# A change to a kernel

A Trainium2 kernel in raw Bass. Each change is traced through the code before it is run; then its result is given, and at the end why.

## The inputs

The reference program's inputs, by name, type and shape:

~~~text
L0_attn_x: float32 [8, 512, 128]
L0_attn_norm_w: float32 [128]
L0_attn_in_proj_w: float32 [772, 128]
L0_attn_conv_w: float32 [256, 1, 4]
L0_attn_conv_b: float32 [256]
L0_attn_A_log: float32 [4]
L0_attn_D: float32 [4]
L0_attn_dt_bias: float32 [4]
L0_attn_out_proj_w: float32 [128, 256]
L0_ffn_Wg: float32 [8, 128]
L0_ffn_W1: float32 [8, 512, 128]
L0_ffn_b1: float32 [8, 512]
L0_ffn_Wo: float32 [128, 256]
L0_ffn_bo: float32 [128]
L1_attn_ln_w: float32 [128]
L1_attn_ln_b: float32 [128]
L1_attn_Wh: float32 [128, 512]
L1_attn_bh: float32 [512]
L1_attn_Wqk: float32 [128, 128]
L1_attn_bqk: float32 [128]
L1_attn_qk_w: float32 [4, 128]
L1_attn_qk_b: float32 [4, 128]
L1_attn_rel_table: float32 [32]
L1_attn_Wout: float32 [256, 128]
L1_attn_bout: float32 [128]
L1_ffn_w_gate: int32 [384, 128]
L1_ffn_w_up: int32 [384, 128]
L1_ffn_w_down: int32 [128, 384]
~~~

## The kernel

This version passes the check below. Parts that the changes do not touch are left out, as marked.

~~~python
import concourse.bass as bass
from concourse import mybir
from contextlib import ExitStack
ALU = mybir.AluOpType
ACT = mybir.ActivationFunctionType
AX = mybir.AxisListType
F32 = mybir.dt.float32
F32R = mybir.dt.float32r
BF16 = mybir.dt.bfloat16
I32 = mybir.dt.int32
U32 = mybir.dt.uint32
P = 128
SEQS, TOK = 8, 512
CH = TOK // P
NT = SEQS * CH
HEADS, HD = 4, 64
INNER = HEADS * HD
EXPERTS, HID = 8, 256
# ... lines 19 to 24 left out
GCAP = tuple(n * TOK for n in GSEQS)
GTILES = tuple(2 * n // P + EXPERTS - 1 for n in GCAP)
GFIRST = (0, GTILES[0])
SLOTS = sum(GTILES)
# ... lines 29 to 37 left out
def build(nc, x_in, vectors, rows, in_wT, W1T, b1, squares, W4, b4, Wff, out):
    ctx = ExitStack()
    with ctx:
# ... lines 41 to 98 left out
        z_cols, near, before = w_in[:, 0:TOK], w_in[:, TOK:TOK + P], w_in[:, TOK + P:TOK + 2 * P]
# ... lines 100 to 138 left out
        g_rows = [nc.dram_tensor(f"g_rows{g}", [GTILES[g] * P, HID], F32, kind="Internal").ap() for g in range(2)]
# ... lines 140 to 144 left out
        NC = NT * HEADS
        dt_t, ecum_t, etail_t, dec_t = (sb(n, [P, SEQS, CH, HEADS]) for n in ("dt_t", "ecum_t", "etail_t", "dec_t"))
        expA = sb("expA", [P, HEADS])
        parts = sb("parts", [P, NT, P], BF16)
# ... lines 149 to 241 left out
        slotT_made, slot_hi, slot_lo, h_made, tanh_made, g_made = (
# ... lines 243 to 253 left out
            return slice(c * P, (c + 1) * P)
        NEARLY, NLOADS = 4, 4
        DCREDIT = 3
        RES_AT = {}
        for i in range(SEQS):
            RES_AT[1, i] = i
        for i in range(3):
            RES_AT[2, i] = SEQS + i
        for i in range(SEQS):
            if i + 3 < SEQS:
                RES_AT[2, i + 3] = len(RES_AT)
            if i > 0:
                RES_AT[3, i - 1] = len(RES_AT)
        RES_AT[3, SEQS - 1] = len(RES_AT)
        for i in range(SEQS):
            RES_AT[4, i] = 3 * SEQS + i
        HI_AT = {0: 0, 2: SEQS, 3: 2 * SEQS}
        PROJ_AT = {0: 0, 2: 1, 3: 2, 1: 3, 4: 4}
        QUADS = [(g, q) for g in range(2) for q in range((GTILES[g] + 3) // 4)]
        def quad_tiles(g, q):
            return range(4 * q, min(4 * q + 4, GTILES[g]))
        def quad_loads(n):
            return 16 * sum(len(quad_tiles(*QUADS[m])) for m in range(n % AHEAD, n + 1, AHEAD))
        def quad_end(n):
            g, q = QUADS[n]
            return GFIRST[g] + quad_tiles(g, q)[-1] + 1
        PAIRS = (max(GTILES) + 1) // 2
        def ring(g, j):
            return 2 * PAIRS * g + j
        def group(i):
            return 0 if i < SPLIT else 1
        def gseqs(g):
            return slice(g * SPLIT, SPLIT + g * (SEQS - SPLIT))
        def gate_at(step):
            return [(i, step - CH * (i + 1)) for i in range(SEQS)]
        def partsT_bank(b):
            return (bank(6)[0:HALF, 0:3 * P // 2], bank(7)[0:HALF, INNER:INNER + 3 * P // 2])[b].bitcast(BF16)
        def cum_own(b):
            return (bank(4)[:, 0:HALF], bank(7)[:, INNER:INNER + HALF])[b]
        def cum_all(b):
            return (bank(4)[:, HALF:2 * HALF], bank(7)[:, INNER + HALF:INNER + 2 * HALF])[b]
        def resB_done(engine, i):
            if i < 3:
                engine.wait_ge(resB_tile, (i + 1) * CH)
            else:
                engine.wait_ge(resB_made, i - 2)
        def z_ring(stage, i):
# ... lines 301 to 309 stand in the diff
        FIRST_Z = (2, 5)
        MOE_BANKS = (2, 7)
# ... lines 312 to 318 stand in the diff
                sp.dma_start(X[:].rearrange("p (j two) c d -> p j (two c) d", two=2)[:, j],
                             x_pairs[j].rearrange("(c p) d -> p c d", p=P)).then_inc(x_loaded, 16)
            def w1_pair(j):
                sp.dma_start(w1.rearrange("p (j two) n -> p j two n", two=2)[:, j],
                             w1_pairs[j].rearrange("e p n -> p e n")).then_inc(w1_loaded, 16)
            x_pairs = x_in.rearrange("(j two) t d -> j (two t) d", two=2)
            w1_pairs = W1T.rearrange("(j two) p n -> j two p n", two=2)
            def next_x(j):
                sp.wait_ge(x_loaded, 16 * j)
                x_pair(j)
            def next_w1(j):
                sp.wait_ge(w1_loaded, 16 * j)
                w1_pair(j)
            x_pair(0)
            for dst, src in ((columns[:], vectors), (w_in[:], in_wT), (shared[:], rows.to_broadcast([P, 296])),
                             (b1r, b1.rearrange("o (e n) -> (o e) n", e=EXPERTS))):
                sp.dma_start(dst, src).then_inc(early_loaded, 16)
            w1_pair(0)
            next_x(1)
            next_w1(1)
            next_x(2)
            for dst, src in ((out_weights[:], squares.rearrange("k p n -> p k n")), (w4[:], W4), (b4r[:], b4),
                             (wffn_i, Wff)):
                sp.dma_start(dst, src).then_inc(weights_loaded, 16)
            next_w1(2)
            next_x(3)
            next_w1(3)
            sp.wait_ge(shifted_made, 2 + len(set(BUCKETS[16:])))
            sp.dma_start(scratch.rearrange("(p n) -> p n", n=65), shifted[:]).then_inc(rel_written, 16)
            sp.wait_ge(rel_written, 16)
            sp.wait_ge(fillers, 1)
            for g in range(P // GROUP):
                sp.dma_start(near[GROUP * g:GROUP * (g + 1), GROUP * g:GROUP * (g + 1)],
                             scratch[0:GROUP * 64].rearrange("(p n) -> p n", n=64)[:, 0:GROUP])\
                  .then_inc(rel_loaded, 16)
            def decay_rows(b):
                half = slice(b * HALF * 3 * P, (b + 1) * HALF * 3 * P)
                sp.wait_ge(parts_made, 6 * b + 6)
                sp.dma_start(parts_scratch[half].rearrange("(p q n) -> p q n", q=3, n=P), cpartsT[b])\
                  .then_inc(parts_written[b], 16)
                sp.wait_ge(parts_written[b], 16)
                sp.dma_start(parts[0:3 * HEADS, b * NT // 2:(b + 1) * NT // 2, :],
                             parts_scratch[half].rearrange("(t r n) -> r t n", r=3 * HEADS, n=P)).then_inc(rows_moved[b], 16)
            decay_rows(0)
            for g in range(2):
                for first in range(0, GROWS[g], CLEAR):
                    sp.dma_start(z_rows[g][first:first + CLEAR, :].rearrange("(p r) d -> p r d", p=P),
# ... lines 366 to 384 left out
            def store_pair(g, j, many):
                r = ring(g, j)
                sp.wait_ge(g_made, GFIRST[g] + j + many)
# ... lines 388 to 392 left out
            for n, (g, q) in enumerate(QUADS):
                for j in quad_tiles(g, q):
                    if j % 2 == 1 or j == GTILES[g] - 1:
                        store_pair(g, j - j % 2, 1 + j % 2)
                    if j == min(4 * q + 2, GTILES[g] - 1) and n + AHEAD < len(QUADS):
# ... lines 398 to 409 left out
        def _(pool):
# ... lines 411 to 433 left out
            def power(stage, i):
                n = stage * SEQS + i
                k = 2 if stage == 2 else 1
                pool.wait_ge(zvar_made, n - SEQS + 1)
                pool.wait_ge(z_made, n * CH)
                pool.tensor_tensor(rstds[:, 0:k], vars_t[:, 0:k], mhalf[:, 0:k], ALU.pow).then_inc(zpow_made, 1)
            def res_power(stage, i):
                pool.wait_ge(rvar_made, RES_AT[stage, i] + 1)
                pool.tensor_tensor(rtemp[:, 0] if stage == 2 else res_rstd[:, i], rvar[:], mhalf[:, 0], ALU.pow)\
                    .then_inc(rpow_made, 1)
            def scatter(i, c):
                if c == 0 and i in (0, SPLIT):
                    pool.wait_ge(cleared[group(i)], 16 * (GROWS[group(i)] // CLEAR))
                pool.wait_ge(dest_made, i + 1)
                pool.wait_ge(z_made, (SEQS + i) * CH + c + 1)
                for k in range(2):
                    pool.indirect_dma_start(z_rows[group(i)], bass.IndirectOffsetOnAxis(ap=dest[:, i, k, c:c + 1], axis=0),
                                            Zr[i % 4][:, c], None).then_inc(scattered[i % 4], 16)
            def gather(t):
                i, c = divmod(t, CH)
                if t in (0, SPLIT * CH):
                    pool.wait_ge(back_made, group(i) + 1)
                    for k in range(4):
                        pool.wait_ge(slot_stored[k], 16 * (PAIRS // 4) * (group(i) + 1))
                if t >= CH:
                    pool.wait_ge(acc_made, t - CH + 1)
                for k in range(2):
                    pool.indirect_dma_start(got[:, c, k], None, g_rows[group(i)],
                                            bass.IndirectOffsetOnAxis(ap=back[:, i, k, c:c + 1], axis=0))\
                        .then_inc(gathered[c], 16)
            def gate(step, place):
                for i, at in gate_at(step):
                    if place == 0 and at == 2:
                        res_power(1, i)
                    if place == 0 and at == 4:
                        power(1, i)
                if place == 1:
                    for i, c in SCATTER_AT.get(step, ()):
                        scatter(i, c)
# ... lines 473 to 523 left out
            def late_dt(part):
# ... lines 525 to 534 left out
                if part == 3:
# ... lines 536 to 540 left out
                    step(pool.tensor_tensor(m[:, 7].rearrange("p (t h) -> p t h", h=HEADS),
                                            dt.rearrange("p (t h) -> p t h", h=HEADS),
                                            expA[:].unsqueeze(1).to_broadcast([P, NT // 2, HEADS]), ALU.mult))
# ... lines 544 to 549 left out
            pool.wait_ge(set_g, 14)
            pool.wait_ge(consts, 13)
            for g in range(P // GROUP):
                pool.memset(before[GROUP * g:GROUP * (g + 1), 0:GROUP * (g + 1)], 0.0).then_inc(fillers, 1)
            pool.wait_ge(fillers, 2 + P // GROUP)
            def convA(i, k):
                if k == 1:
                    pool.wait_ge(tap_made, i * 2 + 2)
                else:
                    pool.wait_ge(conv2_made, i * 3 + k - 1)
                pool.wait_ge(taps_made, i * 3 + k)
                pool.tensor_tensor(u[:, 1, k:], u[:, 1, k:], taps[k - 1][:, 0:TOK - k], ALU.add).then_inc(conv2_made, 1)
            def stepA(i, c, par, first=False, last=False):
                gate(i * CH + c, 0)
                if c + 1 < CH - 1:
                    pool.wait_ge(st_made, i * 3 + c + 1)
                    pool.tensor_tensor(Sd.rearrange("p (h d) -> p h d", h=HEADS),
                                       St.rearrange("p (h d) -> p h d", h=HEADS),
                                       dec_t[:, i, c + 1, :].unsqueeze(2).to_broadcast([P, HEADS, HD]), ALU.mult)\
                        .then_inc(sd_made, 1)
                if c == 1 and not last:
                    convA(i + 1, 1)
                if not (first and c == 0):
                    gateA(i * CH + c - 1, (c + 3) % CH, par if c > 0 else 1 - par)
                if c == 1 and not last:
                    convA(i + 1, 2)
                    convA(i + 1, 3)
                gate(i * CH + c, 1)
                if first:
                    late_dt(c)
            def gateA(t, c, par):
                pool.wait_ge(yf_made, 2 * t + 2)
                pool.wait_ge(gz_made, 2 * (t // CH) + 2)
                pool.tensor_tensor(yf[:, c % 2], yf[:, c % 2], gz[par][:, :, cols(c)], ALU.mult).then_inc(yg_made, 1)
            def stageA(i, par, first=False, last=False):
                for c in range(CH):
                    stepA(i, c, par, first, last)
            for k in range(1, 4):
                convA(0, k)
            stageA(0, 0, first=True)
            pool.wait_ge(rel_loaded, 16 * (P // GROUP))
            pool.affine_select(out=near, in_=near, compare_op=ALU.is_ge, fill=FAR, base=0,
                               pattern=[[1, P]], channel_multiplier=-1).then_inc(fillers, 1)
            stageA(1, 1)
            for n, (lo, w, hi) in enumerate(((w4_lo, w4s, w4_hi), (wff_lo, wff, wff_hi))):
                pool.wait_ge(set_a, n + 3)
                pool.tensor_tensor(lo[:], w[:], hi[:].bitcast(F32), ALU.subtract).then_inc(wlo_made, 1)
# ... lines 597 to 615 stand in the diff
                j = i + 2
                if i + 4 < SEQS:
                    gather((i + 4) * CH)
                    gather((i + 4) * CH + 1)
                power(2 + j // SEQS, j % SEQS)
                if i + 4 < SEQS:
                    gather((i + 4) * CH + 2)
                    gather((i + 4) * CH + 3)
                if i + 3 < SEQS:
                    res_power(2, i + 3)
                if i > 0:
                    res_power(3, i - 1)
                pool.wait_ge(cz_made, (i + 1) * CH)
                pool.tensor_tensor(z1[:], z1[:], bout_rows[:].unsqueeze(1).to_broadcast([P, CH, P]), ALU.add)\
                    .then_inc(czb_made, 1)
            for i in range(SEQS):
                stageC(i)
            power(3, 2)
            res_power(3, SEQS - 1)
            def lastD(i):
                pool.wait_ge(ladd_made, (i + 1) * CH)
                pool.tensor_tensor(X[:, i], X[:, i], last_add, ALU.add).then_inc(x_final, 1)
            def stageD(i, first=0, last=False):
                if not last and first < 2:
                    power(3, i + 2)
                if first < 1:
                    lastD(i - 2)
                if first < 2:
                    res_power(4, i - 1)
            for i in range(SEQS):
                stageD(i, first=max(2 - i, 0), last=i >= SEQS - 2)
            res_power(4, SEQS - 1)
            lastD(SEQS - 2)
        @block.scalar
        def _(act):
            def hi(stage, i, dst, free=None, value=0):
                act.wait_ge(zT_made, HI_AT[stage] + i + 1)
                if free is not None:
                    act.wait_ge(free, value)
                act.activation(dst, bank(5), ACT.Copy).then_inc(hi_made, 1)
            def z(stage, i, tiles=range(CH)):
                n = stage * SEQS + i
                if tiles[0] == 0:
                    act.wait_ge(scale_made, n + 1)
                    if stage == 1:
                        act.wait_ge(zT_made, SEQS)
                        if i > 3:
# ... lines 663 to 681 left out
            def gate(step, place):
                for i, at in gate_at(step):
                    if place == 0 and at in (5, 6):
                        z(1, i, range(2 * at - 10, 2 * at - 8))
                    if place == 0 and at == 7:
                        act.wait_ge(z_cols_T, i + 1)
                        act.wait_ge(logits_made, i)
                        act.activation(z_cols, bank(7), ACT.Copy).then_inc(z_cols_made, 1)
# ... lines 690 to 770 left out
            def stepA(i, c, par, first=False, last=False):
                if c < CH - 1:
                    decayA(i, c + 1)
                gate(i * CH + c, 0)
# ... lines 775 to 801 left out
            siluz(0, 0, 0, None)
            siluz(0, 1, 0, None)
            siluA(0, 0, 0, None)
            bcA(0, 0, 0)
            bcA(0, 1, 0)
            siluA(0, 1, 0, None)
            set_of(ACT.Exp)
            decayA(0, 0)
            dt_exp(1)
            act.wait_ge(weights_loaded, 16 * NLOADS)
            act.activation(out_weights[:, 2:4], out_weights[:, 2:4], ACT.Copy, scale=0.5).then_inc(weights_made, 1)
            stageA(0, 0, first=True)
            act.activation(wffn[:], wffn_i, ACT.Copy).then_inc(weights_made, 1)
            act.wait_ge(set_v, 4)
            act.activation(w4_hi[:], w4s[:], ACT.Copy).then_inc(set_a, 1)
            act.wait_ge(weights_made, 2)
            act.activation(wff_hi[:], wff, ACT.Copy).then_inc(set_a, 1)
            for i in range(1, SEQS):
                stageA(i, i % 2, last=i == SEQS - 1)
            def slot_halves(n):
                act.wait_ge(slotT_made, n + 1)
                if n > 1:
                    act.wait_ge(h_made, quad_end(n - 2))
                act.activation(ZT_hi[n % 2][:], bank(4), ACT.Copy).then_inc(slot_hi, 1)
            def slot_tanh(n):
                act.wait_ge(h_made, n + 1)
                if n >= 4:
                    act.wait_ge(g_made, n - 3)
                act.activation(half_tanh[:, n % 4], bank(H_BANKS[n % 4])[:, HID:2 * HID], ACT.Tanh, scale=0.5).then_inc(tanh_made, 1)
            def accT_copy(t, b):
                act.wait_ge(accT_in_psum, t + 1)
                if t > 1:
                    act.wait_ge(moe_made, t - 1)
                act.activation(accT[:, t % 2], bank(b)[:, 0:HID].rearrange("p (k n) -> p k n", k=2), ACT.Copy)\
                    .then_inc(accT_made, 1)
            def weights_exp(g):
                act.wait_ge(below_made, 2 * (g + 1))
                act.activation(below[:, gseqs(g)], below[:, gseqs(g)], ACT.Exp).then_inc(gate_a, 1)
            slot_halves(0)
            for n, (g, q) in enumerate(QUADS):
                for j in quad_tiles(g, q):
                    if j == 4:
                        weights_exp(g)
                    if g == 0 and 0 < j and j % 2 == 0 and NT + j // 2 - 1 < GATE_END:
                        gate(NT + j // 2 - 1, 0)
                    slot_tanh(GFIRST[g] + j)
                    if j % 4 == 1 and n + 1 < len(QUADS):
# ... lines 849 to 855 stand in the diff
            def siluC(i, par, n):
                act.wait_ge(cproj_made, i * 5 + PROJ_AT[n] + 1)
                if n == 0:
                    act.wait_ge(var_made, i * 4)
                    act.activation(qkf[:], bank(2), ACT.Silu).then_inc(cact_made, 1)
                elif n in (1, 4):
                    k = 1 if n == 1 else 0
                    if not isinstance(i, int) or i > 0:
                        act.wait_ge(o_made, (i - 1) * 2)
                    act.activation(vt[par][:, 2 * k:2 * k + 2, :], bank(3 + k).rearrange("p (c n) -> p c n", c=2),
                                   ACT.Silu).then_inc(cact_made, 1)
                else:
                    if not isinstance(i, int) or i > 0:
                        act.wait_ge(og_made, (i - 1) * 2)
                    act.activation(gt[par][:, n - 2], bank(n - 2), ACT.Silu).then_inc(cact_made, 1)
            def kvC(i, c):
                act.wait_ge(kv_made, i * 3 + c + 1)
                act.wait_ge(o_made, i * 2)
                act.activation(kvs[:, c], bank(3)[:, 0:HID], ACT.Copy, scale=1.0 / GROUP).then_inc(kvs_made, 1)
            def siluD(i, m):
                act.wait_ge(gu_made, i * 3 + m + 1)
                act.wait_ge(hf_made, i * 3 + m + 1)
                act.activation(sg[:, m], bank(GATE_BANKS[m]), ACT.Silu, scale=1.0 / 127).then_inc(sg_made, 1)
            def stageC(i, par, last=False):
                moe = i + 3 < SEQS
                t = (i + 3) * CH
                act.wait_ge(lkT_made, i + 1)
                act.wait_ge(kv_made, i * 3)
                act.activation(lkt[:].rearrange("p c d -> p (c d)"), bank(2), ACT.Copy).then_inc(lkt_made, 1)
                j = i + 1
                hi(2 + j // SEQS, j % SEQS, ZT_hi[j % 2][:], cproj_made, 5 * max(j - 1, 0))
                if moe:
                    accT_copy(t, 0)
                    accT_copy(t + 1, 1)
                kvC(i, 0)
                if moe:
                    accT_copy(t + 2, 0)
                if not last:
                    siluC(i + 1, 1 - par, 0)
                if last:
                    siluD(0, 0)
                kvC(i, 1)
                if moe:
                    accT_copy(t + 3, 1)
                if not last:
                    siluC(i + 1, 1 - par, 2)
                if last:
# ... lines 903 to 952 left out
        def _(dve):
# ... lines 954 to 957 left out
            def stats(stage, i):
                bn_stats(stage, i)
                bn_aggr(stage, i)
# ... lines 961 to 976 left out
            def bn_stats(stage, i):
                n = stage * SEQS + i
                dve.wait_ge(mv_made, n * CH)
                if stage > 0:
                    dve.wait_ge(x_new, n - SEQS + 1)
                for c in range(CH):
                    dve.bn_stats(stats_t[:, c], X[:, i, c]).then_inc(stats_made, 1)
            def bn_aggr(stage, i):
                n = stage * SEQS + i
                dve.wait_ge(stats_made, (n + 1) * CH)
                dve.wait_ge(scale_made, n)
                for c in range(CH):
                    dve.bn_aggr(mv[:, c], stats_t[:, c]).then_inc(mv_made, 1)
                if stage > 0:
                    dve.wait_ge(mv_made, (n + 1) * CH)
                    dve.wait_ge(zpow_made, n - SEQS)
                    ins = dve.tensor_scalar(vars_t[:, 0], mv[:, :, 1], LN_EPS, None, ALU.add)
                    if stage == 2:
                        ins = dve.tensor_scalar(vars_t[:, 1], mv[:, :, 1], 1.0 + LN_EPS, LN_EPS * LN_EPS, ALU.mult, ALU.add)
                    ins.then_inc(zvar_made, 1)
            def x_add(stage, i):
                n = RES_AT[stage, i]
                dve.wait_ge(rpow_made, n + 1)
                if stage == 2:
                    ln_op(dve.tensor_tensor(res_rstd[:, i], rtemp[:, 0], weight[:, i], ALU.mult))
                    dve.wait_ge(ln_step, steps_ln[0])
                for c in range(CH):
                    ins = dve.scalar_tensor_tensor(X[:, i, c], RES[:, i, c], res_rstd[:, i, c:c + 1], X[:, i, c],
                                                   ALU.mult, ALU.add)
                ins.then_inc(x_new, 1)
                constant(stage, i)
# ... lines 1008 to 1020 left out
            def rstats(stage, i):
                rbn_stats(stage, i)
                rbn_aggr(stage, i)
            def rbn_stats(stage, i):
                n = RES_AT[stage, i]
                dve.wait_ge(rmv_made, n * CH)
                if stage == 1:
                    dve.wait_ge(resA_made, (i + 1) * CH)
                elif stage == 2:
                    resB_done(dve, i)
                elif stage == 3:
                    dve.wait_ge(resC_made, i + 1)
                else:
                    dve.wait_ge(resD_made, i + 1)
                for c in range(CH):
                    dve.bn_stats(rstats_t[:, c], RES[:, i, c]).then_inc(rstats_made, 1)
            def rbn_aggr(stage, i):
                n = RES_AT[stage, i]
                dve.wait_ge(rstats_made, (n + 1) * CH)
                dve.wait_ge(rpow_made, n)
                for c in range(CH):
                    dve.bn_aggr(rmv[:, c], rstats_t[:, c]).then_inc(rmv_made, 1)
                dve.wait_ge(rmv_made, (n + 1) * CH)
                ln_op(dve.tensor_copy(means[:, stage - 1, i], rmv[:, :, 0]))
                if stage == 2:
                    ln_op(dve.tensor_tensor(wsquare[:, i], weight[:, i], weight[:, i], ALU.mult))
                    dve.wait_ge(ln_step, steps_ln[0])
                    ln_op(dve.tensor_tensor(wsquare[:, i], wsquare[:, i], rmv[:, :, 1], ALU.mult))
                    dve.wait_ge(ln_step, steps_ln[0])
                    dve.tensor_scalar(rvar[:], wsquare[:, i], LN_EPS, None, ALU.add).then_inc(rvar_made, 1)
                else:
                    dve.tensor_scalar(rvar[:], rmv[:, :, 1], LN_EPS, None, ALU.add).then_inc(rvar_made, 1)
# ... lines 1053 to 1056 left out
            def gate_logits(i, step):
                dve.wait_ge(YT_made, min(step, NT))
                dve.wait_ge(out_made, min(step - 1, NT))
# ... lines 1060 to 1103 left out
            def gate_rows(i, step):
                dve.wait_ge(YT_made, min(step, NT))
                dve.wait_ge(out_made, min(step - 1, NT))
# ... lines 1107 to 1119 left out
            def slot_table(g, part):
                T, done = GTILES[g], g * 15
# ... lines 1122 to 1169 left out
            def gate(step, place):
                for i, at in gate_at(step):
                    if place == 1 and at == 4:
                        scales(1, i)
                    if place == 1 and at == 8:
                        gate_logits(i, step)
                    if place == 2 and at == 8:
                        gate_picks(i)
                    if place == 2 and at == 9:
                        gate_rows(i, step)
                        gate_dests(i)
                    if place == 2 and at in (10, 11, 12) and i + 1 in (SPLIT, SEQS):
                        slot_table(group(i), at - 10)
                    if place == 2 and at == 1:
                        rstats(1, i)
                    if place == 2 and at == 2:
                        x_add(1, i)
                    if place == 2 and at == 3:
                        stats(1, i)
            dve.memset(credit[:, 1:2], 0.0).then_inc(hf_made, DCREDIT)
            def vars0(i):
                bn_aggr(0, i)
# ... lines 1192 to 1206 left out
            cb = lambda a: a.unsqueeze(1).to_broadcast([P, NT // 2, HEADS])
# ... lines 1208 to 1265 left out
            def stage0(i):
                if i + 2 < SEQS:
                    if i % 2 == 0:
                        dve.wait_ge(x_loaded, (i + 4) * 8)
                    bn_stats(0, i + 2)
# ... lines 1271 to 1286 left out
            bn_stats(0, 0)
# ... lines 1288 to 1291 left out
            bn_stats(0, 1)
# ... lines 1293 to 1344 left out
            def residA(t, i, c):
                dve.wait_ge(out_made, t + 1)
                dve.wait_ge(YT_made, min(t + 2, NT))
# ... lines 1348 to 1362 left out
            def stepA(i, c, par, first=False, last=False):
# ... lines 1364 to 1386 left out
                if t == NT - 1:
                    slot_rest(0)
                gate(t, 1)
# ... lines 1390 to 1398 left out
                gate(t, 2)
# ... lines 1400 to 1413 left out
            def slot_gate(n):
                dve.wait_ge(tanh_made, n + 1)
                r = ring(0, n) if n < GTILES[0] else ring(1, n - GTILES[0])
                if r > 7:
                    dve.wait_ge(slot_stored[r // 2 % 4], 16 * (r // 8))
                dve.scalar_tensor_tensor(slot_g[:, r % 8], half_tanh[:, n % 4], 1.0, bank(H_BANKS[n % 4])[:, 0:HID],
                                         ALU.add, ALU.mult).then_inc(g_made, 1)
            def combine(t):
                i, c = divmod(t, CH)
                dve.wait_ge(gathered[c], 32 * (i + 1))
                if t >= CH:
                    dve.wait_ge(accT_in_psum, t - CH + 1)
                dve.scalar_tensor_tensor(acc[:, c], got[:, c, 1], second[:, i, c:c + 1], got[:, c, 0],
                                         ALU.mult, ALU.add).then_inc(acc_made, 1)
            def residB_tile(t):
                i, c = divmod(t, CH)
                dve.wait_ge(moe_made, t + 1)
                ins = dve.scalar_tensor_tensor(RES[:, i, c], bo_rows[:], both[:, i, c:c + 1], bank(MOE_BANKS[t % 2])[:, 0:P],
                                               ALU.mult, ALU.add)
                ins.then_inc(resB_tile, 1)
            def residB(i, b):
                dve.wait_ge(moe_made, (i + 1) * CH)
                for c in range(CH):
                    ins = dve.scalar_tensor_tensor(RES[:, i, c], bo_rows[:], both[:, i, c:c + 1], bank(b)[:, cols(c)],
                                                   ALU.mult, ALU.add)
                ins.then_inc(resB_made, 1)
            residA(NT - 2, SEQS - 1, CH - 2)
            yfA(NT - 1, CH - 1, 1, True)
            slot_gate(0)
            residA(NT - 1, SEQS - 1, CH - 1)
            for n, (g, q) in enumerate(QUADS):
                for j in quad_tiles(g, q):
                    if g == 0 and 0 < j and NT + j // 2 - 1 < GATE_END:
                        if j % 2 == 0:
                            gate(NT + j // 2 - 1, 0)
                            gate(NT + j // 2 - 1, 1)
                        elif j > 2:
                            gate(NT + j // 2 - 1, 2)
                    if j == 3:
                        below_top(g)
                    if j == 6:
                        expert_weights(g)
                    if GFIRST[g] + j > 0:
                        slot_gate(GFIRST[g] + j)
                    if j % 4 == 1 and n + 1 < len(QUADS):
                        slot_rest(n + 1)
                    if g == 1 and j in MOE_AT:
# ... lines 1461 to 1482 stand in the diff
                    dve.wait_ge(o_made, (i - 1) * 2)
                for k in (2, 0, 3, 1):
                    dve.tensor_scalar(qv[par][:, k], qkf[:], qkw[:, k:k + 1], qkb[:, k:k + 1], ALU.mult, ALU.add)\
                       .then_inc(var_made, 1)
            def residC(i):
                dve.wait_ge(czb_made, i + 1)
                dve.wait_ge(cout_made, i + 1)
                dve.tensor_tensor(RES[:, i], z1[:], bank(OUT_BANKS[i]).rearrange("p (c d) -> p c d", c=CH), ALU.add)\
                   .then_inc(resC_made, 1)
            def gatedD(i, m, par):
                dve.wait_ge(sg_made, i * 3 + m + 1)
                dve.scalar_tensor_tensor(hf[par][:, m], bank(UP_BANKS[m]), 1.0 / (127 * 127), sg[:, m],
                                         ALU.mult, ALU.mult).then_inc(hf_made, 1)
            def stageC(i, par, last=False):
                moe = i + 3 < SEQS
                t = (i + 3) * CH
                if moe:
                    combine(t)
                    combine(t + 1)
                quad = at[:, 0].rearrange("p (c i) -> p c i", c=CH)
                lin = at[:, 1].rearrange("p (c i) -> p c i", c=CH)
                dve.wait_ge(s1_made, i + 1)
                dve.scalar_tensor_tensor(quad, bank(6).rearrange("p (c i) -> p c i", c=CH), 1.0 / GROUP,
                                         near.unsqueeze(1).to_broadcast([P, CH, P]), ALU.mult, ALU.add)\
                   .then_inc(att_made, 1)
                dve.wait_ge(s2_made, i + 1)
                dve.tensor_tensor(lin, bank(7).rearrange("p (c i) -> p c i", c=CH),
                                  before.unsqueeze(1).to_broadcast([P, CH, P]), ALU.mult).then_inc(att_made, 1)
                j = i + 1
                lo(2 + j // SEQS, j % SEQS, ZT_lo[j % 2][:], ZT_hi[j % 2][:])
                if moe:
                    combine(t + 2)
                dve.wait_ge(att_made, i * 4 + 1)
                dve.scalar_tensor_tensor(at[:, 0], at[:, 0], 0.0, at[:, 0], ALU.max, ALU.mult).then_inc(att_made, 1)
                if moe:
                    combine(t + 3)
                dve.wait_ge(att_made, i * 4 + 3)
                dve.tensor_tensor(at[:, 0], at[:, 0], at[:, 1], ALU.add).then_inc(att_made, 1)
                j = i + 2
                x_add(2 + j // SEQS, j % SEQS)
                stats(2 + j // SEQS, j % SEQS)
                if i > 0:
                    residC(i - 1)
                if not last:
                    variants(i + 1, 1 - par)
                scales(2 + j // SEQS, j % SEQS)
                if moe:
                    residB(i + 3, 4)
                    rbn_stats(2, i + 3)
                if last:
                    for m in range(EARLY_D):
                        gatedD(0, m, 0)
                for half in range(2):
                    dve.wait_ge(o_made, i * 2 + half + 1)
                    dve.wait_ge(cact_made, i * 5 + 2 + half)
                    dve.wait_ge(cout_made, i)
                    dve.tensor_tensor(og[:, half], bank(6 + half), gt[par][:, half], ALU.mult).then_inc(og_made, 1)
                    if half == 0 and moe:
                        rbn_aggr(2, i + 3)
                if i > 0:
                    rstats(3, i - 1)
                if last:
# ... lines 1545 to 1551 stand in the diff
            gatedD(0, EARLY_D, 0)
            x_add(3, 2)
            stats(3, 2)
            residC(SEQS - 1)
            rstats(3, SEQS - 1)
            scales(3, 2)
            def lastD(i):
                dve.wait_ge(rpow_made, 3 * SEQS + i + 1)
                constant(4, i)
                dve.wait_ge(ln_step, steps_ln[0])
                dve.wait_ge(x_final, i)
                for c in range(CH):
                    dve.tensor_scalar(last_add[:, c], RES[:, i, c], res_rstd[:, i, c:c + 1], res_shift[:, i, c:c + 1],
                                      ALU.mult, ALU.add).then_inc(ladd_made, 1)
            def stageD(i, par, first=0, last=0):
                for m in range(3):
                    if m == 0 and first < 2 and last < 1:
                        x_add(3, i + 2)
                    if first < 1:
                        dve.wait_ge(dn_made, i - 1)
                    if first < 2:
                        gatedD(i, m, par)
                    if m == 0 and first < 2 and last < 1:
                        stats(3, i + 2)
                if first < 2 and last < 2:
                    lo(3, i + 1, ZT_lo[1 - par][:], ZT_hi[1 - par][:])
                if first < 2 and last < 1:
                    scales(3, i + 2)
                if first < 1:
                    lastD(i - 2)
                if first < 2:
                    rstats(4, i - 1)
            for i in range(SEQS):
                stageD(i, i % 2, first=max(2 - i, 0), last=max(i - SEQS + 3, 0) if i > SEQS - 3 else 0)
            i = SEQS - 1
            dve.wait_ge(rmv_made, 4 * SEQS * CH - CH)
            for half in range(2):
                dve.wait_ge(resD_made, SEQS + half)
                for c in (2 * half, 2 * half + 1):
                    dve.bn_stats(rstats_t[:, c], RES[:, i, c]).then_inc(rstats_made, 1)
                if half == 0:
                    lastD(SEQS - 2)
            rbn_aggr(4, i)
            dve.wait_ge(rpow_made, 4 * SEQS)
            ln_op(dve.scalar_tensor_tensor(rtemp[:, 1], means[:, 3, i], -1.0, res_rstd[:, i], ALU.mult, ALU.mult))
            dve.wait_ge(ln_step, steps_ln[0])
            dve.tensor_tensor(res_shift[:, i], offset[:, i], rtemp[:, 1], ALU.add).then_inc(last_shift, 1)
            dve.wait_ge(last_shift, 1)
# ... lines 1600 to 1608 left out
        def _(pe):
# ... lines 1610 to 1626 left out
            def gate(step, place):
                for i, at in gate_at(step):
                    if place == at - 7 and at in (8, 9):
                        if step < NT:
                            pe.wait_ge(yf_made, 2 * (step - 1))
                        else:
                            pe.wait_ge(resA_made, NT)
                    if place == 2 and at == 9:
                        last = i + 1 in (SPLIT, SEQS)
                        rank = bank(2)[:, 3 * P:3 * P + CH * EXPERTS]
                        total = bank(2)[:, 3 * P + CH * EXPERTS:3 * P + (CH + 1) * EXPERTS]
                        pe.wait_ge(lg_read, i + 1)
                        for k in range(5):
                            pe.matmul(bank(2)[:, 3 * P:4 * P], ident[:], ident[:], start=True, stop=True)
                        pe.wait_ge(pick_made, i + 1)
                        pe.matmul(rank, earlier[:], pickb[:].rearrange("p c e -> p (c e)"), start=True, stop=False,
                                  skip_group_check=True)
                        pe.matmul(rank.rearrange("p (c e) -> p c e", c=CH), onesb[:],
                                  counts[:, i].unsqueeze(1).to_broadcast([P, CH, EXPERTS]), start=False, stop=False,
                                  skip_group_check=True)
                        for c in range(CH - 1):
                            n = CH - 1 - c
                            ins = pe.matmul(rank[:, (c + 1) * EXPERTS:].rearrange("p (c e) -> p c e", c=n), onesb[:],
                                            pickb[:, c].unsqueeze(1).to_broadcast([P, n, EXPERTS]), start=False,
                                            stop=c == CH - 2 and not last, skip_group_check=True)
                        if last:
                            pe.matmul(total, onesb[:], counts[:, i], start=False, stop=False, skip_group_check=True)
                            for c in range(CH):
                                ins = pe.matmul(total, onesb[:], pickb[:, c], start=False, stop=c == CH - 1,
                                                skip_group_check=True)
                        ins.then_inc(rank_made, 1)
                    if place == 1 and at == 8:
                        pe.wait_ge(z_cols_made, i + 1)
                        pe.wait_ge(rk_read, i)
                        for c in range(CH):
                            ins = pe.matmul(bank(2)[:, 3 * P + c * EXPERTS:3 * P + (c + 1) * EXPERTS], z_cols[:, cols(c)],
                                            wg[:], start=True, stop=True, skip_group_check=True)
                        ins.then_inc(logits_made, 1)
                    if place == 0 and at == 7:
                        pe.wait_ge(z_made, (SEQS + i + 1) * CH)
                        pe.wait_ge(st_made, 3 * min(step // CH + 1, SEQS))
                        pe.wait_ge(z_cols_made, i)
                        for c in range(CH):
                            ins = pe.transpose(bank(7)[:, cols(c)], Zr[i % 4][:, c], ident[:])
                        ins.then_inc(z_cols_T, 1)
# ... lines 1672 to 1773 left out
            def slot_T(n):
# ... lines 1775 to 1777 left out
                if n == 0:
                    pe.wait_ge(E_made, NT)
# ... lines 1780 to 1783 left out
            def stepA(i, c, par, first=False, last=False):
# ... lines 1785 to 1787 left out
                gate(t, 0)
                if t == NT - 1:
# ... lines 1790 to 1818 left out
                gate(t, 1)
                gate(t, 2)
# ... lines 1821 to 1851 left out
            def slot_h(n, quad, j, expert):
                if n == 0:
                    pe.wait_ge(gz_made, 2 * SEQS)
                elif n == 2:
                    pe.wait_ge(dtx_made, NT)
                    pe.wait_ge(btok_made, 3 * SEQS)
                elif n == 3:
                    pe.wait_ge(M_made, NT)
                elif n > 3:
                    pe.wait_ge(g_made, n - 3)
# ... lines 1862 to 1874 left out
            def moe_out(t, b):
                pe.wait_ge(accT_made, t + 1)
                if t == 0:
                    pe.wait_ge(resA_made, NT)
# ... lines 1879 to 1887 left out
            for n, (g, q) in enumerate(QUADS):
# ... lines 1889 to 1894 left out
                for j in tiles:
                    if g == 0 and 0 < j and NT + j // 2 - 1 < GATE_END:
                        if j % 2 == 0:
                            gate(NT + j // 2 - 1, 0)
                            gate(NT + j // 2 - 1, 1)
                        elif j > 2:
                            gate(NT + j // 2 - 1, 2)
                    slot_h(GFIRST[g] + j, n, j, experts[j - 4 * q])
                    if g == 0 and j == 0:
                        outA(NT - 2, CH - 2)
                        yT_A(NT - 1, CH - 1)
                    if g == 0 and j == 1:
                        pe.wait_ge(resA_made, NT - 1)
                        outA(NT - 1, CH - 1)
                    if j % 4 == 1 and n + 1 < len(QUADS):
                        slot_T(n + 1)
                    if g == 1 and j - 4 in MOE_AT:
                        moe_out(MOE_AT.index(j - 4), MOE_BANKS[MOE_AT.index(j - 4) % 2])
                    if g == 1 and j - 2 in MOE_AT:
                        accT_B(MOE_AT.index(j - 2), 6)
# ... lines 1915 to 2021 left out
            zT(2, 0, g_made, SLOTS - 2)
# ... lines 2023 to 2100 left out
~~~

## The check

Each version is built for the chip and then run in the instruction-level simulator with its race detector on. The run must end, and the outputs must be finite and agree with the reference within bounds. A version can fail by a data race, a semaphore race, a deadlock, NaN or inf, wrong values, a read of memory that it has not written, or a refusal by the build. The simulator fills memory that was never written with NaN and refuses most reads of bytes that still belong to an earlier tile.

## Change 1, to the kernel above

~~~diff
--- before.py
+++ after.py
@@ -301,9 +301,9 @@
             return {0: 0, 1: i % 4, 2: i % 2, 3: 0}[stage]
         SCATTER_AT = {14: ((0, 0),), 15: ((0, 1),), 16: ((0, 2),), 18: ((0, 3), (1, 0)), 19: ((1, 1),), 20: ((1, 2),),
                       22: ((1, 3), (2, 0)), 23: ((2, 1),), 24: ((2, 2),), 26: ((2, 3), (3, 0)), 27: ((3, 1),),
-                      28: ((3, 2), (3, 3)), 30: ((4, 0),), 31: ((4, 1),), 32: ((4, 2), (4, 3)),
-                      34: ((5, 0), (5, 1)), 36: ((5, 2), (5, 3)), 38: ((6, 0), (6, 1)), 39: ((6, 2), (6, 3)),
-                      42: ((7, 0), (7, 1)), 43: ((7, 2), (7, 3))}
+                      28: ((3, 2), (3, 3)), 30: ((4, 0),), 31: ((4, 1),)}
+        SCATTER_TILE = ((4, 2, 0), (4, 3, 2), (5, 0, 5), (5, 1, 9), (5, 2, 11), (5, 3, 13), (6, 0, 15), (6, 1, 17),
+                        (6, 2, 19), (6, 3, 21), (7, 0, 23), (7, 1, 25), (7, 2, 27), (7, 3, 29))
         GATE_END = CH * SEQS + 13
         H_BANKS = (0, 1, 3, 5)
         LATE_CUM, LATE_ROWS = 5, 9
@@ -312,7 +312,7 @@
         OUT_BANKS = [5, 5, 5, 5, 4, 4, 5, 5]
         GATE_BANKS, UP_BANKS = (0, 4, 3), (1, 2, 6)
         EARLY_D = 2
-        MOE_AT = (14, 16, 18, 20, 22, 24, 26, 28, 30, 32, 33, 34)
+        MOE_AT = (8, 10, 12, 14, 16, 18, 20, 22, 24, 26, 28, 30)
         @block.sync
         def _(sp):
             def x_pair(j):
@@ -597,19 +597,23 @@
             for i in range(2, SEQS):
                 stageA(i, i % 2, last=i == SEQS - 1)
             gateA(NT - 1, CH - 1, 1)
-            for step in range(NT, GATE_END):
-                gate(step, 0)
-                gate(step, 1)
-            for t in range(2 * CH + 3):
+            power(1, SEQS - 2)
+            for i, c, tile in SCATTER_TILE:
+                pool.wait_ge(g_made, tile + 1)
+                scatter(i, c)
+                if (i, c) == (4, 3):
+                    res_power(1, SEQS - 1)
+                if (i, c) == (5, 0):
+                    power(1, SEQS - 1)
+            for t in range(4 * CH):
+                pool.wait_ge(g_made, GTILES[0] + 2 * t + 2)
                 gather(t)
-            res_power(2, 0)
-            gather(3 * CH - 1)
-            gather(3 * CH)
-            power(2, 0)
-            gather(3 * CH + 1)
-            gather(3 * CH + 2)
-            gather(3 * CH + 3)
-            res_power(2, 1)
+                if t == 9:
+                    res_power(2, 0)
+                if t == 12:
+                    power(2, 0)
+                if t == 14:
+                    res_power(2, 1)
             power(2, 1)
             res_power(2, 2)
             def stageC(i):
@@ -849,7 +853,7 @@
                         slot_halves(n + 1)
                     if g == 1 and j - 2 in MOE_AT:
                         accT_copy(MOE_AT.index(j - 2), 6)
-                    if g == 1 and j == 34:
+                    if g == 1 and j == 30:
                         z(2, 0)
             hi(2, 0, ZT_hi[0][:], h_made, quad_end(len(QUADS) - 2))
             set_of(ACT.Silu)
@@ -1461,22 +1465,19 @@
                         combine(MOE_AT.index(j))
                     if g == 1 and j - 5 in MOE_AT:
                         residB_tile(MOE_AT.index(j - 5))
-                    if g == 1 and j in (26, 34):
-                        rbn_stats(2, (j - 26) // 8)
-                    if g == 1 and j in (27, 35):
-                        rbn_aggr(2, (j - 27) // 8)
-                    if g == 1 and j in (30, 37):
-                        x_add(2, (j - 30) // 7)
-                    if g == 1 and j == 31:
-                        bn_stats(2, 0)
-                    if g == 1 and j == 32:
-                        bn_aggr(2, 0)
-                    if g == 1 and j == 33:
+                    if g == 1 and j in (20, 28, 36):
+                        rbn_stats(2, (j - 20) // 8)
+                    if g == 1 and j in (21, 29, 37):
+                        rbn_aggr(2, (j - 21) // 8)
+                    if g == 1 and j in (24, 33):
+                        x_add(2, (j - 24) // 9)
+                    if g == 1 and j in (25, 34):
+                        bn_stats(2, (j - 25) // 9)
+                    if g == 1 and j in (26, 35):
+                        bn_aggr(2, (j - 26) // 9)
+                    if g == 1 and j == 29:
                         scales(2, 0)
             lo(2, 0, ZT_lo[0][:], ZT_hi[0][:])
-            bn_stats(2, 1)
-            residB_tile(3 * CH - 1)
-            bn_aggr(2, 1)
             def variants(i, par):
                 dve.wait_ge(cact_made, i * 5 + 1)
                 if not isinstance(i, int) or i > 0:
@@ -1545,7 +1546,6 @@
                     lo(3, 1, ZT_lo[1][:], ZT_hi[1][:])
             variants(0, 0)
             scales(2, 1)
-            rstats(2, 2)
             dve.wait_ge(fillers, 7)
             for i in range(SEQS):
                 stageC(i, i % 2, last=i == SEQS - 1)
~~~

### Trace

1. The diff, hunk by hunk.
 - `SCATTER_AT` loses its entries from step 32 on; new `SCATTER_TILE` lists fourteen triples (i, c, tile).
 - `MOE_AT` goes from (14 … 32, 33, 34) to (8, 10, … 30), still twelve entries; it touches PE, Activation and DVE order in group 1, banks 2, 7 and 6.
 - Pool tail: the `gate(step, …)` loop for steps NT to GATE_END-1 goes; `power`, `res_power`, scatters and gathers are listed by hand with waits on `g_made`.
 - Activation: `z(2, 0)` moves from j == 34 to j == 30.
 - DVE: `rbn_stats`, `rbn_aggr`, `x_add`, `bn_stats`, `bn_aggr`, `scales` move in group 1; trailing `bn_stats(2, 1)`, `residB_tile(11)`, `bn_aggr(2, 1)` go; `rstats(2, 2)` goes.

2. Constants. NT = 32, GATE_END = 45. H_BANKS has 4 entries. SPLIT and GSEQS are left out. GTILES = 2*n*512/128+7 = 8n+7 for n sequences. `below_top` and j up to 37 in the passing code need GTILES[1] ≥ 38, so n ≥ 4; 8·4+7 = 39. With SEQS = 8 and a 4/4 split, both are 39, SLOTS = 78, PAIRS = 20, and `PAIRS // 4` = 5. That agrees with `16 * (PAIRS // 4) * (group+1)`. SPLIT = 4 is consistent with every printed line.

3. Are all scatters issued once? Printed `SCATTER_AT` covers (0,0)…(3,3), (4,0), (4,1). `SCATTER_TILE` begins at (4,2) and ends at (7,3). Total 18+14 = 32. Steps up to 31 run inside stageA through `gate(i*CH+c, 1)`. All tiles are covered.

4. The removed pool gate loop also issued `res_power(1, i)` and `power(1, i)` at steps ≥ 32. With at = step-4(i+1): at 2 gives step 4i+6, at 4 gives 4i+8. For i=6: `res_power` at 30 (inside stageA), `power` at 32 (removed, now `power(1, SEQS - 2)`). For i=7: 34 and 36, now `res_power(1, 7)` after (4,3) and `power(1, 7)` after (5,0). i=5 is at 26 and 28, untouched. Each is kept once, in order.

5. Pool order against DVE order: can a new `g_made` wait in front of a power cycle? `res_power(1, 7)` follows scatter (4,3), which waits `g_made` ≥ 3. DVE does `x_add(1,7)` at step 34 place 2, that is NT + j//2 - 1 = 34, j = 6 or 7; j odd > 2 gives place 2, so j = 7. Step 33 place 2 (at 1: `rstats(1,7)`) is j = 5. Before j = 5's gate DVE has done `slot_gate(0..4)`, g_made = 5. So g_made ≥ 3 is met. rvar arrives at j = 5, `rpow_made` is needed at j = 7, after g_made = 7. The pool needs only 3 and rvar: fine. Scatter (4,3) also needs `z_made` (SEQS+4)*4+4 and `dest_made` ≥ 5: sequence 4's z is at step 5..6+20 = 26, and dests at step 20+9 = 29. These precede.

6. `power(1, 7)` follows (5,0), which waits g_made ≥ 6 and dest_made ≥ 6. Dests of i=5 come at step 24+9 = 33, place 2, j = 5, in the same call as `rstats(1,7)`. `stats(1,7)` is at step 35 place 2, j = 9; g_made before that is 9 (slots 0..8). `scales(1,7)` at step 36 place 1, j = 10. `power` awaits zvar from j = 9 and is needed at j = 10; (5,0) needs g_made 6, available. Then (5,1) waits 10, after power; slot_gate(9) comes in j = 9. `power(1,6)` needs zvar of step 31; `scales(1,6)` at step 32, j = 2, and pool `power(1,6)` has no g_made wait in front. Its `z_made` ≥ 14*4 = 56: z of i=5 is at steps 24+5, 24+6 = 30. `power(1,7)` needs z_made ≥ 60, z of i=6 at steps 33, 34, Activation j = 4, 6. Good.

7. Scatter waits against dest: i=6 dests at step 28+9 = 37, place 2, j = 13; (6,0) waits g_made 16. i=7 at step 41, j = 21; (7,0) waits 24. No cycle as those come first on DVE. Does z need scatter completion? `Zr[i % 4]` is written by z(1,i) for i > 3 (lines left out, `if i > 3`), presumably awaiting scattered[i%4] of i-4. For i=7 that needs scatter of (3,3), step 28: earlier. i=6 needs (2,3). `slot_stored` / slot reading: the rows that `slot_T` transposes in group 0 are loaded from group 0's z_rows, from scatters of 0..3, unaffected; group 1's quad loads need the scatters of 4..7.

8. Does the wait on tile 29 for (7,3) delay group 1? SP's loads for group 1 are issued in QUADS order with AHEAD in advance, at j == min(4q+2, …) after store_pair waits. The load of group 1 quad 0 happens AHEAD quads earlier than n = 10. If AHEAD = 4, quad 6, j = 26, blocked on scattered counts until g_made = 30. While SP waits, `store_pair` of later tiles waits: `slot_gate(n)` for r > 7 waits `slot_stored[r//2%4]` ≥ 16*(r//8). At j = 26 SP has stored pairs to j = 25; slot 34 (r = 34) needs pair r 26/27. slot_gate(29) needs r=21's pair stored. DVE reaches 30 g_made without the blocked stores: slots up to 33 are free. AHEAD is left out; with an earlier value the blocking tile is at 4q+2, and after it 8 slots are free from the last stored pair (j-1 stored at j odd): blocked at j = 22 gives stored through 21, slot_gate(29) needs 20/21. That is still free. But loads already in flight must also cover the quads: quad 7 spans 28..31 and was loaded before. AHEAD ≥ 3 would be enough for the printed lines; the old kernel scattered (7,3) at step 43, j about 24-25, with a similar bound. For AHEAD = 5 at j = 22, quad 5: it holds.

9. Pool gathers: Pool waits g_made ≥ 39+2t+2, then `gather(t)` for t = 0 waits `back_made` ≥ 1 and all slot_stored ≥ 80. Are 20 pairs of group 0 stored before? r ≤ 38, pairs 0..19, five per ring semaphore: 80. For t=0 g_made ≥ 41 means group 1 tile 1. DVE `combine(MOE_AT.index(j))` at j = 8 awaits gathered of t=0: g_made there is ≥ 39+9. gather(t) needs tile 2t+1; combine(t) is at j = 8+2t. Last: t = 15 needs g_made ≥ 71 = tile 32.

10. gather(t) for t ≥ 4 also waits `acc_made` ≥ t-3, combine(t-4) at j = 2t: gather(4) needs combine(0) at j=8 and g_made 39+10, tile 9. slot_gate(9) follows combine(0). Its user combine(4) is at j = 16. gather(15) needs acc_made 12, combine(11) at j = 30, satisfied. Later t = 12..15 combines are in stageC(0) of DVE, after the loop. Pool `gather((i+4)*CH)` with i=0 is t = 16, following 15: contiguous. group(i=4) needs back_made 2: t = 16 = SPLIT*CH.

11. Pool powers interleaved. `res_power(2,0)` after gather(9), which needs g_made 39+20=59 (tile 19) and acc_made 6 = combine(5), j = 18. Its rvar: DVE rbn_aggr(2,0) at j = 21, x_add at j = 24. `power(2,0)` after gather(12): tile 25, acc_made 9 = combine(8) at j = 24. zvar from bn_aggr j = 26, scales j = 29. Between, DVE combine(9) at 26, combine(10) at 28 need gathers 9 and 10; gather(10) needs tile 21, acc 7 (j=20). gather(10) sits behind `res_power(2,0)`, met at j = 21: fine. `gather(13)` is behind power(2,0). `res_power(2,1)` after gather(14): tile 30, acc_made 11 = combine(10) at j = 28. rvar(2,1) at j = 29 rbn_aggr; x_add(2,1) at j = 33. g_made for tile 30 at j = 30, before 33. Then gather(15), acc 12 = j 30, tile 31 (39+32=71 means tile 31): fine. `power(2,1)`: zvar at j = 35, scales(2,1) after the loop. `res_power(2,2)`: rvar at j = 37.

12. rvar is single-buffered: rbn_aggr(2,1) at 29 waits rpow_made ≥ RES_AT[2,1] = 9, that is res_power(2,0), done. rbn_aggr(2,2) waits rpow ≥ 10, res_power(2,1), done. `rbn_stats(2,i)` waits `resB_tile` ≥ (i+1)*CH: residB_tile(t) at j = MOE_AT[t]+5, t=3 at j=19, t=7 at j=27, t=11 at j=35. rbn_stats at 20, 28, 36: each follows. Loop range: j up to 38, so 36, 37 exist.

13. `bn_stats(2,0)` at 25 needs x_new ≥ 16-7 = 9: x_add(1,·) 8 plus x_add(2,0). mv_made ≥ 64. bn_stats(2,1) at 34 waits mv_made 68 from j=26, x_new 10 from j = 33. bn_aggr(2,1) waits `scale_made` ≥ 17, scales(2,0) at 29; zpow_made 9 from power(2,0), done. `scales(2,0)` needs zpow of power(2,0): Pool has gather(10), (11), (12) in front: gather(12) needs acc 9 (j=24) and tile 25 (j=25). Met before 29.

14. z(2,0) on Activation at j == 30 waits scale_made 17: DVE j = 29. Activation j=30 also does accT_copy(MOE_AT.index(28)). slot_tanh precedence: DVE at j = 29 needs slot_tanh(≤29), already issued. Z destinations for stage 2 use ring `i % 2`, unchanged. With j = 30 earlier, z reads X written at 24: ordered through scale_made.

15. MoE bank timing: the moved `moe_out` starts at group 1 PE j = 12 (j-4), `accT_B` at j = 10 uses bank 6, accT_copy j=10, combine j=8. Does anything else use banks 2, 7, 6 there? Gate work in banks 2 and 7 is g == 0 only. H_BANKS are 0,1,3,5; bank 4 is slot_T. The last: accT_B j=32, moe_out j=34, residB_tile j=35; PE order before residB in DVE. Was `residB_tile(11)` after the loop formerly because 34+5 = 39 > 38; now 35, and its removal matches. moe_out bank reuse: t and t+2 share a bank; moe_out(t+2) at j = 4 later than moe_out(t), with residB_tile(t) one j after. Its wait is left out (lines 1879 to 1887), but the passing order with steps 32, 33, 34 was tighter.

16. PE blocking: accT_B(t) at j = 10+2t awaits acc_made t+1 from DVE j = 8+2t; DVE runs j on slot_gate needing PE slot_h j. accT_B after slot_h(j=10), DVE at j=8 needs only earlier. Activation accT_copy at j=10+2t after slot_tanh. moe_out waits accT_made. No cycle. Gate `second`/weights for combine(0): `weights_exp(0)` in group 0 at j=4, `expert_weights(0)` j=6; but combine needs `second` for sequences of group 0, and t ≤ 15 are all group 0. Fine.

17. Removed `rstats(2, 2)` is replaced at j 36/37; the pool's res_power(2,2) remains. The DVE stageC `x_add(2, 2)` still finds it.

18. Weighing: the riskiest new access is `gather` of g_rows 0 and the late scatter (7,3), closed by the slot_stored waits and by the eight-slot ring arithmetic of step 8; group 1 loads depend on left-out lines. No cycle or uncovered read appears on the printed lines. The forecast is that the kernel runs to its end with right values.

Verdict before the run: it passes the check (chance of passing: 75 in 100).

### Result

The version passed the check. It also gave the right result on a Trainium2 chip.

## Why change 1 passed

A near version deadlocked:

~~~text
DeadlockException: Deadlock detected!
simulate(): machine quiescent with 16 timeline(s) still parked — deadlock:
  Core 0: DVE waits for PL, PL waits for DVE.
  Core 0: DVE is stuck at I-4713 (EventSemaphore, just before kernel.py:973): zpow (Sem212) is 6 and must be >= 7. PL I-1212 (TensorTensor, kernel.py:439) would add 1, but comes 12 instructions after I-1192, where PL is stuck; 16 more instructions would add to it.
  Core 0: PL is stuck at I-1192 (EventSemaphore, just before kernel.py:450): S_g (Sem221) is 2 and must be >= 3. DVE I-4718 (TensorScalarPtr, kernel.py:1422) would add 1, but comes 3 instructions after I-4713, where DVE is stuck; 75 more instructions would add to it.
[cut]
~~~

From that version to this one:

~~~diff
--- before.py
+++ after.py
@@ -598,4 +598,5 @@
                 stageA(i, i % 2, last=i == SEQS - 1)
             gateA(NT - 1, CH - 1, 1)
+            power(1, SEQS - 2)
             for i, c, tile in SCATTER_TILE:
                 pool.wait_ge(g_made, tile + 1)
~~~

The near version broke in the Pool list that replaces the removed `gate(step, …)` loop. That loop also issued `power(1, 6)`, at step 4·7 + 4 = 32. `power(1, SEQS - 2)` restores it, ahead of every new `g_made` wait.

The rule is in the code and the message: each engine's stream stops at an unmet wait, so an increment queued behind a wait that depends on it never comes.

The near version differs by that one line. Pool passed (4, 2, 0) and stopped on (4, 3, 2), which needs `g_made` ≥ 3 ("S_g … is 2"). DVE was stopped with `zpow` at 6 needing 7. Its site lies in left-out lines and is likely the helper `scales(1, 6)`, called at step 32, place 1. At j = 2 that call stands before `slot_gate(2)`, the third increment of `g_made`. The next `zpow` increment, I-1212, stood 20 instruction ids after Pool's stop at I-1192; in the printed order it is `power(1, SEQS - 1)` after (5, 0).

Here `power(1, 6)` waits only on `zvar_made` and `z_made` ≥ 56, both produced by step 31. DVE then passes j = 2 and raises `g_made` to 3. The simulator passed this version, and separately the chip result was right.

The trace in hindsight. Step 6 decided it: "`power(1,6)` has no g_made wait in front", with `scales(1,6)` at j = 2. The closing step instead ranked a gather and scatter (7,3) as riskiest; the near run shows that leaving out this power deadlocks.

Step 2: "`below_top` and j up to 37": `below_top` needs only j = 3. Step 9: "≥ 71 = tile 32": 71 − 39 = 32 tiles, so the last is tile 31. Step 11: "gather(14): tile 30": the wait is 39 + 28 + 2 = 69, so tile 29. Neither tile slip changes an order. Step 8: "AHEAD ≥ 3 would be enough" does not hold on its own assumption that SP blocks until `g_made` is 30: AHEAD = 6 would block SP at j = 18 with pairs stored through 17, and `slot_gate(26)` would wait for pair 18/19 with `g_made` at 26. Its "j about 24-25" for the old (7,3) is also unsupported: no printed wait in the old Pool loop ties a step to a tile, and `dest_made` ≥ 8 comes at DVE j = 21.

Steps 2 (the 4/4 split), 7 (`Zr` reuse) and 8 (`AHEAD`) rested on left-out lines. The message's 2 + 1 + 75 = 78 confirms SLOTS but not the split. The pass settles that no deadlock occurs there.

To carry over. When a loop of per-step calls on one engine is replaced by a hand-written list with new waits, check that each increment the loop made is still issued, and before any wait whose producer depends on it.
